# A change to a kernel

A Trainium2 kernel in Tile for eight cores. Each change is traced through the code before it is run; then its result is given, and at the end why.

## The reference

~~~python
import numpy as np
import jax
import jax.numpy as jnp
def _softmax(x, axis=-1):
    return jax.nn.softmax(x, axis=axis)
def _gelu(x):
    return jax.nn.gelu(x, approximate=True)
def _silu(x):
    return jax.nn.silu(x)
def _sigmoid(x):
    return jax.nn.sigmoid(x)
def _layernorm(x, axis=-1, eps=1e-05):
    m = jnp.mean(x, axis=axis, keepdims=True)
    v = jnp.var(x, axis=axis, keepdims=True)
    return (x - m) / jnp.sqrt(v + eps)
def _scatter_add(tgt, idx, src, axis=0):
    return tgt.at[idx].add(src)
def _segment_sum(src, seg, n):
    return jax.ops.segment_sum(src, seg, n)
kernel_name = 'mk_adj_resnorm_d1_adj_r2_06c082'
def setup_float32(seed: int=0):
    np.random.seed(seed)
    _w = jnp.asarray
    def _rec_inputs():
        import jax
        import jax.numpy as jnp
        _gk = jax.random.key(0)
        x = -0.0002928 + 1 * jax.random.normal(jax.random.fold_in(_gk, 1), (8, 2048, 128), jnp.float32)
        _a = jax.random.bernoulli(jax.random.fold_in(_gk, 2), 0.0078125, (8, 2048, 2048))
        _a = jnp.logical_or(_a, jnp.eye(2048, dtype=bool))
        _af = _a.astype(jnp.float32)
        _af = _af * jax.random.uniform(jax.random.fold_in(_gk, 3), (8, 2048, 2048), jnp.float32, 0.05, 1)
        adj = _af
        return (x, adj)
    x, adj = _rec_inputs()
    def _L0_gnn_setup():
        import jax, jax.numpy as jnp
        import numpy as np
        ALPHA = 0.2
        MLP_ALPHA = 0.01
        EPS = 1e-05
        def leaky(x, a):
            return jnp.where(x >= 0, x, a * x)
        key = jax.random.key(0)
        ks = jax.random.split(key, 12)
        B, N, FIN, FOUT, K = (4, 2048, 128, 128, 64)
        s = 0.05
        return {'h': jax.random.normal(ks[0], (B, N, FIN), jnp.float32), 'adj': jax.random.uniform(ks[1], (B, N, N), jnp.float32), 'W': jax.random.normal(ks[2], (FIN, FOUT), jnp.float32) * s, 'a': jax.random.normal(ks[3], (FOUT, 1), jnp.float32) * s, 'ln_g': jnp.ones((FOUT,), jnp.float32), 'ln_b': jnp.zeros((FOUT,), jnp.float32), 'W1': jax.random.normal(ks[4], (FOUT, FOUT), jnp.float32) * s, 'b1': jnp.zeros((FOUT,), jnp.float32), 'W2': jax.random.normal(ks[5], (FOUT, FOUT), jnp.float32) * s, 'b2': jnp.zeros((FOUT,), jnp.float32), 'W3': jax.random.normal(ks[6], (FOUT, FOUT), jnp.float32) * s, 'b3': jnp.zeros((FOUT,), jnp.float32), 'k': K}
    _L0_gnn_all = _L0_gnn_setup()
    _L0_gnn_in = {k: v for k, v in _L0_gnn_all.items() if k in ('W', 'a', 'ln_g', 'ln_b', 'W1', 'b1', 'W2', 'b2', 'W3', 'b3')}
    del _L0_gnn_all
    return {'x': x, 'adj': adj, 'L0_gnn_W': _L0_gnn_in['W'], 'L0_gnn_a': _L0_gnn_in['a'], 'L0_gnn_ln_g': _L0_gnn_in['ln_g'], 'L0_gnn_ln_b': _L0_gnn_in['ln_b'], 'L0_gnn_W1': _L0_gnn_in['W1'], 'L0_gnn_b1': _L0_gnn_in['b1'], 'L0_gnn_W2': _L0_gnn_in['W2'], 'L0_gnn_b2': _L0_gnn_in['b2'], 'L0_gnn_W3': _L0_gnn_in['W3'], 'L0_gnn_b3': _L0_gnn_in['b3']}
def reference_float32(x, adj, L0_gnn_W, L0_gnn_a, L0_gnn_ln_g, L0_gnn_ln_b, L0_gnn_W1, L0_gnn_b1, L0_gnn_W2, L0_gnn_b2, L0_gnn_W3, L0_gnn_b3):
    import jax
    import jax.numpy as jnp
    def _L0_gnn_ref(h, adj, W, a, ln_g, ln_b, W1, b1, W2, b2, W3, b3, k):
        import jax, jax.numpy as jnp
        import numpy as np
        ALPHA = 0.2
        MLP_ALPHA = 0.01
        EPS = 1e-05
        def leaky(x, a):
            return jnp.where(x >= 0, x, a * x)
        Wh = h @ W
        B, N, Fd = Wh.shape
        C = N // k
        Whc = Wh.reshape(B, C, k, Fd)
        e = leaky(jnp.squeeze(Whc @ a, -1), ALPHA)
        idx = jnp.arange(C)
        blocks = adj.reshape(B, C, k, C, k)[:, idx, :, idx, :]
        blocks = jnp.transpose(blocks, (1, 0, 2, 3))
        scores = jax.nn.softmax(blocks * e[..., :, None], axis=-1)
        out = jnp.einsum('bcij,bcjf->bcif', scores, Whc)
        y = leaky(out @ W1 + b1, MLP_ALPHA)
        y = leaky(y @ W2 + b2, MLP_ALPHA)
        y = y @ W3 + b3
        z = y + out
        mu = jnp.mean(z, axis=-1, keepdims=True)
        var = jnp.var(z, axis=-1, keepdims=True)
        z = (z - mu) / jnp.sqrt(var + EPS) * ln_g + ln_b
        return z.reshape(B, N, Fd)
    x = _layernorm(x + _L0_gnn_ref(x, adj, L0_gnn_W, L0_gnn_a, L0_gnn_ln_g, L0_gnn_ln_b, L0_gnn_W1, L0_gnn_b1, L0_gnn_W2, L0_gnn_b2, L0_gnn_W3, L0_gnn_b3, 64), axis=-1)
    return x
_drawn_inputs = setup_float32
def setup_float32(seed=0):
    import zlib
    import numpy as np
    out = dict(_drawn_inputs(seed))
    spreads = {'L0_gnn_ln_g': (1.0, 0.2),
     'L0_gnn_ln_b': (0.0, 0.1),
     'L0_gnn_b1': (0.0, 0.1),
     'L0_gnn_b2': (0.0, 0.1),
     'L0_gnn_b3': (0.0, 0.1)}
    factors = {'adj': 6.205, 'L0_gnn_a': 5.857}
    for name, (base, spread) in spreads.items():
        noise = np.random.default_rng([zlib.crc32(name.encode()), seed]).standard_normal(out[name].shape)
        drawn = base * np.exp(spread * noise) if base else spread * noise
        out[name] = jnp.asarray(drawn.astype(out[name].dtype))
    for name, factor in factors.items():
        out[name] = (out[name] * factor).astype(out[name].dtype)
    return out
def setup_inputs():
    return {k: jnp.asarray(v).astype(jnp.bfloat16) for k, v in setup_float32(0).items()}
def reference(**inputs):
    out = reference_float32(**{k: v.astype(jnp.float32) for k, v in inputs.items()})
    return jax.tree.map(lambda v: v.astype(jnp.bfloat16), out)
~~~

## The kernel

This version passes the check below.

~~~python
from concourse import bass, mybir
from concourse.libnrt import ArmIdentity, get_dma_mask_from_physical
BF = mybir.dt.bfloat16
F32 = mybir.dt.float32
ACTF = mybir.ActivationFunctionType
ALU = mybir.AluOpType
AX = mybir.AxisListType
ET = mybir.EngineType
SIZES = (4, 4, 4, 4)
STARTS = tuple(sum(SIZES[:c]) for c in range(len(SIZES)))
NCH = len(SIZES)
EPS = 1e-5
TAGS = {"A": 3, "Y": 3, "R": 2}
ARMS = [ArmIdentity(k, n=128) for k in range(128)]
BY_LOGICAL = {a.logical: a for a in ARMS}
def input_shard_spec():
    b = ("core_a", "core_b", "hbm")
    return {"x": (b, None, None), "adj": (b, None, None)}
def _ap(base, offset, dims):
    return bass.AP(tensor=base.tensor, offset=base.offset + offset, ap=dims)
def kernel(tc, ins, outs):
    nc = tc.nc
    x, adj, out = ins["x"], ins["adj"], outs[0]
    ab = adj[0, 0:1, 0:1]
    n0 = SIZES[0]
    n1 = SIZES[1]
    groups = ((0, n0), (n0, n1), (n0 + n1, 16 - n0 - n1))
    with tc.sbuf_pool(name="const", bufs=1) as cp, \
         tc.sbuf_pool(name="io", bufs=1) as io, \
         tc.sbuf_pool(name="work", bufs=2) as wk, \
         tc.psum_pool(name="ps", bufs=1) as ps:
        hng, adg, apg = [], [], []
        for g, (t0, n) in enumerate(groups):
            hng.append(io.tile([128, n, 128], BF, name=f"hn{g}"))
            adg.append(io.tile([128, n, 64], BF, name=f"ad{g}"))
            apg.append(io.tile([128, n, 128], BF, name=f"ap{g}"))
        def view(tiles, c):
            g = min(c, 2)
            t0 = STARTS[c] - groups[g][0]
            return tiles[g][:, t0:t0 + SIZES[c], :]
        xi = [io.tile([128, n, 128], BF, name=f"xi{c}") for c, n in enumerate(SIZES)]
        res = [io.tile([128, n, 128], BF, name=f"res{c}") for c, n in enumerate(SIZES)]
        recv = [io.tile([128, 7, n * 128], BF, name=f"recv{c}") for c, n in enumerate(SIZES)]
        ident = cp.tile([128, 128], BF, name="ident")
        nc.vector.memset(ident[:], 0.0)
        nc.gpsimd.affine_select(out=ident[:], in_=ident[:], compare_op=ALU.not_equal, fill=1.0, base=0,
                                pattern=[[-1, 128]], channel_multiplier=1)
        for t in apg:
            nc.vector.memset(t[:], 0.0)
        def load_h(g, eng):
            t0, n = groups[g]
            eng.dma_start(out=hng[g][:], in_=x[0, t0 * 128:(t0 + n) * 128, :].rearrange("(t p) f -> p t f", p=128))
        def load_adj(g, padded, eng):
            t0, n = groups[g]
            for h in range(2):
                src = _ap(ab, (2 * t0 + h) * 64 * 2049, [[2048, 64], [128 * 2049, n], [1, 64]])
                if padded:
                    dst = apg[g][h * 64:(h + 1) * 64, :, h * 64:(h + 1) * 64]
                else:
                    dst = adg[g][h * 64:(h + 1) * 64, :, :]
                eng.dma_start(out=dst, in_=src)
        def load_xi(c, eng):
            t0, n = STARTS[c], SIZES[c]
            eng.dma_start(out=xi[c][:], in_=x[0, t0 * 128:(t0 + n) * 128, :].rearrange("(p r) f -> p r f", p=128))
        wts = {n: cp.tile([128, 128], BF, name="w_" + n) for n in ("W", "W1", "W2", "W3")}
        arow = cp.tile([128, 128], BF, name="arow")
        gcol = cp.tile([128, 1], BF, name="gcol")
        brow = {n: cp.tile([128, 128], BF, name="row_" + n) for n in ("b1", "b2", "b3", "ln_b")}
        def load_row(t, src, eng):
            eng.dma_start(out=t[:], in_=_ap(src, 0, [[0, 128], [1, 128]]))
        load_h(0, nc.sync)
        nc.scalar.dma_start(out=wts["W"][:], in_=ins["L0_gnn_W"][:, :])
        load_row(arow, ins["L0_gnn_a"][0:1, 0:1], nc.scalar)
        load_adj(0, False, nc.sync)
        load_adj(0, True, nc.sync)
        nc.scalar.preload_act_table_set("natural_log_exp_and_others")
        for n in ("W1", "W2", "W3"):
            nc.gpsimd.dma_start(out=wts[n][:], in_=ins["L0_gnn_" + n][:, :])
        load_row(brow["ln_b"], ins["L0_gnn_ln_b"][0:1], nc.gpsimd)
        nc.gpsimd.dma_start(out=gcol[:], in_=ins["L0_gnn_ln_g"][:].rearrange("(p o) -> p o", o=1))
        for n in ("b1", "b2", "b3"):
            load_row(brow[n], ins["L0_gnn_" + n][0:1], nc.sync)
        for g in (1, 2):
            load_h(g, nc.sync)
            load_adj(g, False, nc.sync)
            load_adj(g, True, nc.sync)
            if g == 1:
                load_xi(0, nc.sync)
        for c in range(1, NCH):
            load_xi(c, nc.sync)
        epst = cp.tile([128, 1], F32, name="epst")
        nc.vector.memset(epst[:], EPS)
        bones = cp.tile([128, 128], BF, name="bones")
        nc.vector.memset(bones[:], 0.0)
        for h in range(2):
            nc.vector.memset(bones[h * 64:(h + 1) * 64, h * 64:(h + 1) * 64], 1.0)
        i2 = cp.tile([128, 64, 4], BF, name="i2")
        for h in range(2):
            sl = slice(h * 64, (h + 1) * 64)
            nc.vector.tensor_copy(i2[sl, :, :], ident[sl, sl].unsqueeze(2).to_broadcast([64, 64, 4]))
        cmat = cp.tile([128, 128], BF, name="cmat")
        nc.vector.tensor_scalar(cmat[:], ident[:], -1.0 / 128, None, ALU.add)
        pts = [cp.tile([128, 4, 128], BF, name=f"pt{i}") for i in range(2)]
        for t in pts:
            nc.vector.memset(t[:], 0.0)
        ones = cp.tile([128, 1], BF, name="ones")
        nc.vector.memset(ones[:], 1.0)
        i4 = cp.tile([128, 128, 4], BF, name="i4")
        nc.gpsimd.tensor_copy(i4[:], ident[:].unsqueeze(2).to_broadcast([128, 128, 4]))
        navg = cp.tile([128, 1], BF, name="navg")
        nc.vector.memset(navg[:], -1.0 / 128)
        avg = cp.tile([128, 1], BF, name="avg")
        nc.vector.memset(avg[:], 1.0 / 128)
        PE, ACT, DVE, POOL = "PE", "ACT", "DVE", "POOL"
        ops, by_name = [], {}
        def op(name, eng, dur, deps, fn, prio, alloc=None, frees=(), at=0.0):
            o = dict(name=name, eng=eng, dur=dur, deps=deps, fn=fn, prio=prio, alloc=alloc, frees=frees, at=at)
            ops.append(o)
            by_name[name] = o
        def act(cols, extra=0):
            return cols / 1.2 + 51 + extra
        def dve(cols, rate=0.96):
            return cols / rate + 69
        def pe(cols, k=1):
            return cols / 1.9 + 12 * k
        T = {}
        def psum(tag, shape, dt, name):
            return ps.tile(shape, dt, name=name, tag=tag, bufs=TAGS[tag])
        def prep_op(name, eng, pairs, deps, prio, scale=None, at=0.0, transpose=None):
            def f_mm():
                if transpose is not None:
                    p = psum("Y", [128, 128], BF, "prep_tp")
                    nc.tensor.transpose(p[:], transpose()[:], ident[:])
                else:
                    p = psum("Y", [128, 128], F32, "prep_ps")
                    for i, (l, r) in enumerate(pairs):
                        nc.tensor.matmul(p[:], T[l][:], T[r][:], start=(i == 0), stop=(i == len(pairs) - 1))
                T["ps_" + name] = p
            def f_keep():
                t = cp.tile([128, 128], BF, name=name)
                p = T["ps_" + name]
                if eng == ACT:
                    nc.scalar.activation(t[:], p[:], ACTF.Copy, scale=1.0 if scale is None else scale)
                elif scale is None:
                    nc.vector.tensor_copy(t[:], p[:])
                else:
                    nc.vector.tensor_scalar(t[:], p[:], scale, None, ALU.mult)
                T[name] = t
            op("ps_" + name, PE, 110 * max(1, len(pairs or ())), deps, f_mm, prio, alloc="Y", at=at)
            op(name, eng, act(128) if eng == ACT else dve(128), ["ps_" + name], f_keep, prio, frees=("ps_" + name,))
        T["W1"], T["W2"], T["W3"], T["C"], T["I"] = wts["W1"], wts["W2"], wts["W3"], cmat, ident
        T["b2"] = brow["b2"]
        def f_wprod():
            T["wprod"] = cp.tile([128, 128], F32, name="wprod")
            nc.vector.tensor_tensor(T["wprod"][:], wts["W"][:], arow[:], ALU.mult)
        def f_wa():
            T["wa"] = cp.tile([128, 1], BF, name="wa")
            with nc.allow_low_precision("bf16 attention vector"):
                nc.vector.tensor_reduce(T["wa"][:], T["wprod"][:], AX.X, ALU.add)
        op("wprod", DVE, 202, [], f_wprod, -2, at=3600)
        op("wa", DVE, 202, ["wprod"], f_wa, -2)
        prep_op("WT", ACT, None, [], 0.4, transpose=lambda: wts["W"], at=3300)
        prep_op("W1p", DVE, [("WT", "W1")], ["WT"], 0.4, at=4000)
        prep_op("W1pT", ACT, [("W1", "WT")], ["WT"], 0.5, scale=0.01, at=4000)
        prep_op("W12", DVE, [("W1pT", "W2")], ["W1pT"], 0.5, at=4900)
        prep_op("W2T", ACT, None, [], 0.5, transpose=lambda: wts["W2"], at=4900)
        prep_op("W3T", ACT, None, [], 0.5, transpose=lambda: wts["W3"], at=5400)
        prep_op("B1T", DVE, None, [], 0.5, transpose=lambda: brow["b1"], scale=0.01, at=5500)
        prep_op("B2", ACT, [("B1T", "W2"), ("I", "b2")], ["B1T"], 0.5, at=6000)
        prep_op("W3C", DVE, [("W3T", "C")], ["W3T"], 0.6)
        prep_op("W23", ACT, [("W2T", "W3C")], ["W2T", "W3C"], 0.6, scale=0.01)
        prep_op("WCt", DVE, [("WT", "C"), ("W1pT", "W23")], ["W23", "W1pT"], 0.6)
        prep_op("B2T", DVE, None, ["B2"], 0.6, transpose=lambda: T["B2"], scale=0.01)
        prep_op("B3T", ACT, None, [], 0.6, transpose=lambda: brow["b3"], at=6300)
        prep_op("B3", ACT, [("B3T", "C"), ("B2T", "W3C")], ["B3T", "B2T", "W3C"], 0.6)
        T["B1"] = brow["b1"]
        def f_dgg():
            gf = cp.tile([128, 1], F32, name="gf")
            nc.vector.tensor_copy(gf[:], gcol[:])
            T["dgg"] = cp.tile([128, 128], BF, name="dgg")
            nc.vector.tensor_scalar(T["dgg"][:], cmat[:], gf[:, 0:1], None, ALU.mult)
        op("dgg", DVE, 400, [], f_dgg, 0.7, at=6500)
        def f_lnbc():
            lsum = cp.tile([128, 1], F32, name="lsum")
            nc.vector.tensor_reduce(lsum[:], brow["ln_b"][:], AX.X, ALU.add)
            lmean = cp.tile([128, 1], F32, name="lmean")
            nc.vector.tensor_scalar(lmean[:], lsum[:], -1.0 / 128, None, ALU.mult)
            T["lnbc"] = cp.tile([128, 128], BF, name="lnbc")
            nc.vector.tensor_scalar(T["lnbc"][:], brow["ln_b"][:], lmean[:, 0:1], None, ALU.add)
        op("lnbc", DVE, 700, [], f_lnbc, 0.45, at=6000)
        def tiny(shape, name, dt=F32):
            return wk.tile(shape, dt, name=name, tag=name, bufs=3)
        def big(shape, name, bufs=2, dt=BF):
            return wk.tile(shape, dt, name=name, tag=name, bufs=bufs)
        def add_chunk(c):
            n = SIZES[c]
            N = n * 128
            K = {}
            g = min(c, 2)
            hn, ad, apd = view(hng, c), view(adg, c), view(apg, c)
            t_h = (2900, 7000, 9500)[g]
            t_a = (4000, 8200, 11500)[g]
            t_x = 8500 if c == 0 else 12000 + 500 * c
            pa, pb, pc = c + 0.3, c, c - 0.2
            def o(name, eng, dur, deps, prio, alloc=None, frees=(), at=0.0):
                def deco(fn):
                    def q(d):
                        return d[1:] if d[0] == "!" else f"{d}.{c}"
                    op(f"{name}.{c}", eng, dur, [q(d) for d in deps], fn, prio, alloc, [q(d) for d in frees], at)
                return deco
            @o("amx", DVE, dve(64 * n), [], pa, at=t_a)
            def _():
                K["am"] = tiny([128, 2, n], "am")
                nc.vector.tensor_reduce(K["am"][:, 0, :], ad, AX.X, ALU.max)
            @o("amn", DVE, dve(64 * n), ["amx"], pa, at=t_a)
            def _():
                nc.vector.tensor_reduce(K["am"][:, 1, :], ad, AX.X, ALU.min)
            @o("htp", PE, pe(N), [], pa, alloc="A", at=t_h)
            def _():
                K["ht_ps"] = psum("A", [128, N], BF, "ht_ps")
                for m in range(n):
                    nc.tensor.transpose(K["ht_ps"][:, m * 128:(m + 1) * 128], hn[:, m, :], ident[:])
            @o("ht", ACT, act(N), ["htp"], pa, frees=["htp"])
            def _():
                K["ht"] = big([128, N], "ht")
                nc.scalar.copy(K["ht"][:], K["ht_ps"][:])
            @o("ex", PE, 2 * n * 32, ["ht", "!wa"], pa, alloc="A")
            def _():
                K["ex"] = psum("A", [128, 2, n], F32, "ex_ps")
                for m in range(n):
                    nc.tensor.matmul(K["ex"][:, 0, m:m + 1], K["ht"][:, m * 128:(m + 1) * 128], T["wa"][:], start=True, stop=True)
                hv = K["ht"][:].rearrange("k (p r) -> k r p", r=n)
                for r in range(n):
                    nc.tensor.matmul(K["ex"][:, 1, r:r + 1], hv[:, r, :], navg[:], start=True, stop=True)
            @o("e2", DVE, 70, ["ex"], pa)
            def _():
                K["e2"] = tiny([128, n], "e2")
                nc.vector.tensor_scalar(K["e2"][:], K["ex"][:, 0, :], 0.2, None, ALU.mult)
            @o("el", DVE, 73, ["e2"], pa, frees=["ex"])
            def _():
                K["el"] = tiny([128, n], "el", BF)
                nc.vector.tensor_tensor(K["el"][:], K["ex"][:, 0, :], K["e2"][:], ALU.max)
            @o("em", DVE, 77, ["el", "amn"], pa)
            def _():
                K["em"] = tiny([128, 2, n], "em")
                nc.vector.scalar_tensor_tensor(K["em"][:], K["am"][:], -1.0, K["el"][:].unsqueeze(1).to_broadcast([128, 2, n]), ALU.mult, ALU.mult)
            @o("de", DVE, dve(64 * n, 1.92), ["el"], pa)
            def _():
                K["de"] = big([128, 64, n], "de")
                nc.vector.tensor_tensor(K["de"][:], i2[:, :, 0:n], K["el"][:].unsqueeze(1).to_broadcast([128, 64, n]), ALU.mult)
            @o("nm", DVE, 73, ["em"], pa)
            def _():
                K["nm"] = tiny([128, n], "nm", BF)
                nc.vector.tensor_tensor(K["nm"][:], K["em"][:, 0, :], K["em"][:, 1, :], ALU.min)
            @o("dm", DVE, dve(64 * n, 1.92), ["nm"], pa)
            def _():
                K["dm"] = big([128, 64, n], "dm")
                nc.vector.tensor_tensor(K["dm"][:], i2[:, :, 0:n], K["nm"][:].unsqueeze(1).to_broadcast([128, 64, n]), ALU.mult)
            @o("nx", ACT, 54, ["ex"], pa + 0.2, frees=["ex"])
            def _():
                K["nx"] = tiny([128, n], "nx")
                nc.scalar.copy(K["nx"][:], K["ex"][:, 1, :])
            @o("s1", PE, pe(64 * n, n), ["de"], pa, alloc="A")
            def _():
                K["s"] = psum("A", [128, n, 64], F32, "s_ps")
                for m in range(n):
                    nc.tensor.matmul(K["s"][:, m, :], apd[:, m, :], K["de"][:, :, m], start=(m == 0), stop=False)
            @o("s2", PE, pe(64 * n, n), ["dm", "s1"], pa)
            def _():
                for m in range(n):
                    nc.tensor.matmul(K["s"][:, m, :], bones[:], K["dm"][:, :, m], start=False, stop=(m == n - 1))
            @o("exp", ACT, 2 * act(64 * n), ["s2"], pa, frees=["s1"])
            def _():
                pt = pts[c % len(pts)]
                for h in range(2):
                    sl = slice(h * 64, (h + 1) * 64)
                    nc.scalar.activation(pt[sl, 0:n, sl], K["s"][sl], ACTF.Exp)
                K["PT"] = pt[:, 0:n, :].rearrange("k m c -> k (m c)")
            @o("g", PE, pe(N, n), ["exp"], pa, alloc="A")
            def _():
                K["g"] = psum("A", [128, N], F32, "g_ps")
                for m in range(n):
                    nc.tensor.matmul(K["g"][:, m * 128:(m + 1) * 128], hn[:, m, :], K["PT"][:, m * 128:(m + 1) * 128], start=True, stop=True)
            @o("GT", ACT, act(N), ["g"], pa, frees=["g"])
            def _():
                K["GT"] = big([128, N], "GT")
                nc.scalar.copy(K["GT"][:], K["g"][:])
            @o("d", PE, n * 32, ["exp"], pa + 0.2, alloc="A")
            def _():
                K["d"] = psum("A", [128, n], F32, "d_ps")
                pv = K["PT"].rearrange("k (p r) -> k r p", r=n)
                for r in range(n):
                    nc.tensor.matmul(K["d"][:, r:r + 1], pv[:, r, :], ones[:], start=True, stop=True)
            @o("eps2", ACT, 54, ["d"], pa + 0.2, frees=["d"])
            def _():
                K["eps2"] = tiny([128, n], "eps2")
                nc.scalar.activation(K["eps2"][:], K["d"][:], ACTF.Square, scale=float(EPS ** 0.5))
            @o("xpb", POOL, 1105 * n / 4, ["!lnbc"], pa, at=t_x)
            def _():
                K["xpb"] = big([128, n, 128], "xpb", 3)
                nc.gpsimd.tensor_tensor(K["xpb"][:], xi[c][:], T["lnbc"][:].unsqueeze(1).to_broadcast([128, n, 128]), ALU.add)
            @o("xpc", POOL, 1000 * n / 4, ["xpb", "nx"], pa)
            def _():
                K["xpc"] = big([128, n, 128], "xpc", 3)
                nc.gpsimd.tensor_tensor(K["xpc"][:], K["xpb"][:], K["nx"][:].unsqueeze(2).to_broadcast([128, n, 128]), ALU.add)
            def chain(key, first, *pairs):
                if first:
                    K[key] = psum("Y", [128, N], F32, key)
                for i, (l, r, last) in enumerate(pairs):
                    nc.tensor.matmul(K[key][:], T[l][:], r, start=(first and i == 0), stop=last)
            @o("y1a", PE, pe(N), ["exp"], pb, alloc="Y")
            def _():
                chain("y1p", True, ("B1", K["PT"], False))
            @o("y1b", PE, pe(N), ["y1a", "GT", "!W1p"], pb)
            def _():
                chain("y1p", False, ("W1p", K["GT"][:], True))
            @o("y1", ACT, act(N), ["y1b"], pb, frees=["y1a"])
            def _():
                K["y1"] = big([128, N], "y1")
                nc.scalar.activation(K["y1"][:], K["y1p"][:], ACTF.Relu, scale=0.99)
            @o("y2a", PE, pe(2 * N), ["y1b", "!W12", "!B2"], pb, alloc="Y")
            def _():
                chain("y2p", True, ("B2", K["PT"], False), ("W12", K["GT"][:], False))
            @o("y2b", PE, pe(N), ["y2a", "y1"], pb)
            def _():
                chain("y2p", False, ("W2", K["y1"][:], True))
            @o("y2", ACT, act(N), ["y2b"], pb, frees=["y2a"])
            def _():
                K["y2"] = big([128, N], "y2")
                nc.scalar.activation(K["y2"][:], K["y2p"][:], ACTF.Relu, scale=0.99)
            @o("za", PE, pe(3 * N), ["y2b", "!W23", "!WCt", "!B3", "y1"], pb, alloc="Y")
            def _():
                chain("zp", True, ("B3", K["PT"], False), ("WCt", K["GT"][:], False), ("W23", K["y1"][:], False))
            @o("zb", PE, pe(N), ["za", "y2"], pb)
            def _():
                chain("zp", False, ("W3C", K["y2"][:], True))
            @o("zc", ACT, act(N), ["zb"], pb, frees=["za"])
            def _():
                K["zc"] = big([128, N], "zc")
                nc.scalar.copy(K["zc"][:], K["zp"][:])
            @o("sq", DVE, dve(N, 1.92), ["zc"], pc)
            def _():
                K["sq"] = big([128, N], "sq")
                nc.vector.tensor_tensor(K["sq"][:], K["zc"][:], K["zc"][:], ALU.mult)
            @o("ra", PE, pe(N, n), ["zc", "!dgg"], pc, alloc="R")
            def _():
                K["r"] = psum("R", [128, n, 128], F32, "r_ps")
                zv = K["zc"][:].rearrange("f (p r) -> f r p", r=n)
                for r in range(n):
                    nc.tensor.matmul(K["r"][:, r, :], zv[:, r, :], T["dgg"][:], start=(r == 0), stop=False)
            @o("v", PE, n * 32, ["sq"], pc, alloc="A")
            def _():
                K["v"] = psum("A", [128, n], F32, "v_ps")
                sqv = K["sq"][:].rearrange("f (p r) -> f r p", r=n)
                for r in range(n):
                    nc.tensor.matmul(K["v"][:, r:r + 1], sqv[:, r, :], avg[:], start=True, stop=True)
            @o("va", DVE, 73, ["v", "eps2"], pc, frees=["v"])
            def _():
                K["va"] = tiny([128, n], "va")
                nc.vector.tensor_tensor(K["va"][:], K["v"][:], K["eps2"][:], ALU.add)
            @o("lv", ACT, 97, ["va"], pc)
            def _():
                K["lv"] = tiny([128, n], "lv")
                nc.scalar.activation(K["lv"][:], K["va"][:], ACTF.Ln)
            @o("std", ACT, 97, ["lv"], pc)
            def _():
                K["std"] = tiny([128, n], "std", BF)
                nc.scalar.activation(K["std"][:], K["lv"][:], ACTF.Exp, scale=0.5)
            @o("ve", DVE, 71, ["va"], pc)
            def _():
                K["ve"] = tiny([128, n], "ve")
                nc.vector.tensor_scalar(K["ve"][:], K["va"][:], EPS, None, ALU.mult)
            @o("dg", DVE, dve(N, 1.92), ["std"], pc)
            def _():
                K["dg"] = big([128, 128, n], "dg")
                nc.vector.tensor_tensor(K["dg"][:], i4[:, :, 0:n], K["std"][:].unsqueeze(1).to_broadcast([128, 128, n]), ALU.mult)
            @o("rb", PE, pe(N, n), ["dg", "xpc", "ra"], pc)
            def _():
                for r in range(n):
                    nc.tensor.matmul(K["r"][:, r, :], K["dg"][:, :, r], K["xpc"][:, r, :], start=False, stop=(r == n - 1))
            @o("bn", DVE, 200 * n, ["rb"], pc)
            def _():
                K["st"] = tiny([128, n, 6], "st")
                for r in range(n):
                    nc.vector.bn_stats(K["st"][:, r, :], K["r"][:, r, :])
            @o("ag", DVE, 75 * n, ["bn"], pc)
            def _():
                K["mv"] = tiny([128, n, 2], "mv")
                for r in range(n):
                    nc.vector.bn_aggr(K["mv"][:, r, :], K["st"][:, r, :])
            @o("s0", DVE, 73, ["ag", "ve"], pc)
            def _():
                K["s0"] = tiny([128, n], "s0")
                nc.vector.tensor_tensor(K["s0"][:], K["mv"][:, :, 1], K["ve"][:], ALU.add)
            @o("ls", ACT, 97, ["s0"], pc)
            def _():
                K["ls"] = tiny([128, n], "ls")
                nc.scalar.activation(K["ls"][:], K["s0"][:], ACTF.Ln)
            @o("sc", ACT, 97, ["ls"], pc)
            def _():
                K["sc"] = tiny([128, n], "sc")
                nc.scalar.activation(K["sc"][:], K["ls"][:], ACTF.Exp, scale=-0.5)
            @o("f", DVE, dve(N), ["sc"], pc, frees=["ra"])
            def _():
                nc.vector.tensor_tensor(res[c][:], K["r"][:], K["sc"][:].unsqueeze(2).to_broadcast([128, n, 128]), ALU.mult)
            @o("send", POOL, 1200, ["f"], pc)
            def _():
                send(c)
        def send(c):
            n = SIZES[c]
            for arm in tc.SwitchCoreId([ET.Pool, ET.SP], n=128):
                rank = arm.logical % 8
                base = arm.logical - rank
                if rank:
                    dst = BY_LOGICAL[base]
                    mask = get_dma_mask_from_physical(arm.pa.phys, dst.pa.phys)
                    cc.remote_dma(recv[c][:, rank - 1, :], res[c][:].rearrange("p r f -> p (r f)"),
                                  remote_sem=cc.sems[c], pid=dst.pa.pnc, routing_id=dst.pa.rid,
                                  dma_engine_mask=mask)
                else:
                    if c == 0:
                        cc.wait_entry_barrier(synchronizes=[])
                    total = 0
                    for i in range(1, 8):
                        src = BY_LOGICAL[base + i]
                        total += get_dma_mask_from_physical(src.pa.phys, arm.pa.phys).bit_count()
                    cc.wait_inc(cc.sems[c], total, acquire=[recv[c][:]])
                    t0 = STARTS[c]
                    o = out[:, t0 * 128:(t0 + n) * 128, :].rearrange("b (p r) f -> p b (r f)", r=n)
                    nc.sync.dma_start(out=o[:, 0, :], in_=res[c][:].rearrange("p r f -> p (r f)"))
                    nc.sync.dma_start(out=o[:, 1:8, :], in_=recv[c][:])
        for c in range(NCH):
            add_chunk(c)
        def schedule():
            hop = {PE: 190, ACT: 150, DVE: 130, POOL: 150}
            free = {PE: 0.0, ACT: 2900.0, DVE: 2500.0, POOL: 6700.0}
            end, order = {}, []
            allocs = {t: [] for t in TAGS}
            readers = {}
            for o in ops:
                for f in o["frees"]:
                    readers.setdefault(f, []).append(o["name"])
            todo = list(ops)
            while todo:
                best = None
                for i, o in enumerate(todo):
                    if any(d not in end for d in o["deps"]):
                        continue
                    t = max([o["at"], free[o["eng"]]] + [end[d] + (hop[by_name[d]["eng"]] if by_name[d]["eng"] != PE or o["eng"] != PE else 0)
                                                         for d in o["deps"]])
                    if o["alloc"]:
                        done = allocs[o["alloc"]]
                        if len(done) >= TAGS[o["alloc"]]:
                            prev = readers[done[-TAGS[o["alloc"]]]]
                            if any(r not in end for r in prev):
                                continue
                            t = max([t] + [end[r] + hop[by_name[r]["eng"]] for r in prev])
                    key = (t, o["prio"], i)
                    if best is None or key < best[0]:
                        best = (key, o)
                (t, _, _), o = best
                end[o["name"]] = t + o["dur"]
                free[o["eng"]] = t + o["dur"]
                if o["alloc"]:
                    allocs[o["alloc"]].append(o["name"])
                order.append(o)
                todo.remove(o)
            return order
        with tc.collective(replica_groups=[list(range(8))], shared_outs=[t[:] for t in recv], sems=NCH) as cc:
            with tc.manual_schedule(engines={ET.PE, ET.Activation, ET.DVE, ET.Pool}):
                for o in schedule():
                    o["fn"]()
~~~

## The check

Each version is built for the chip and then run in the instruction-level simulator with its race detector on. The run must end, and the outputs must be finite and agree with the reference within bounds. A version can fail by a data race, a semaphore race, a deadlock, NaN or inf, wrong values, a read of memory that it has not written, or a refusal by the build. The simulator fills memory that was never written with NaN and refuses most reads of bytes that still belong to an earlier tile. Tile gives a tile its slot at its first write; tiles of one tag take their slots in the order in which the code first writes them, while other ready work may be reordered; a deadlock over slots is found when the kernel is built.

## Change 1, to the kernel above

~~~diff
--- before.py
+++ after.py
@@ -6,7 +6,7 @@
 ALU = mybir.AluOpType
 AX = mybir.AxisListType
 ET = mybir.EngineType
-SIZES = (4, 4, 4, 4)
+SIZES = (2, 4, 4, 4, 2)
 STARTS = tuple(sum(SIZES[:c]) for c in range(len(SIZES)))
 NCH = len(SIZES)
 EPS = 1e-5
@@ -45,8 +45,9 @@
         nc.vector.memset(ident[:], 0.0)
         nc.gpsimd.affine_select(out=ident[:], in_=ident[:], compare_op=ALU.not_equal, fill=1.0, base=0,
                                 pattern=[[-1, 128]], channel_multiplier=1)
-        for t in apg:
-            nc.vector.memset(t[:], 0.0)
+        nc.vector.memset(apg[0][:], 0.0)
+        wz = cp.tile([128, 512], BF, name="wz")
+        nc.vector.memset(wz[:], 0.0)
         def load_h(g, eng):
             t0, n = groups[g]
             eng.dma_start(out=hng[g][:], in_=x[0, t0 * 128:(t0 + n) * 128, :].rearrange("(t p) f -> p t f", p=128))
@@ -88,29 +89,29 @@
                 load_xi(0, nc.sync)
         for c in range(1, NCH):
             load_xi(c, nc.sync)
-        epst = cp.tile([128, 1], F32, name="epst")
-        nc.vector.memset(epst[:], EPS)
         bones = cp.tile([128, 128], BF, name="bones")
         nc.vector.memset(bones[:], 0.0)
         for h in range(2):
             nc.vector.memset(bones[h * 64:(h + 1) * 64, h * 64:(h + 1) * 64], 1.0)
+        ones = cp.tile([128, 1], BF, name="ones")
+        nc.vector.memset(ones[:], 1.0)
+        navg = cp.tile([128, 1], BF, name="navg")
+        nc.vector.memset(navg[:], -1.0 / 128)
+        avg = cp.tile([128, 1], BF, name="avg")
+        nc.vector.memset(avg[:], 1.0 / 128)
+        pts = [cp.tile([128, 4, 128], BF, name=f"pt{i}") for i in range(2)]
+        nc.vector.memset(pts[0][:], 0.0)
         i2 = cp.tile([128, 64, 4], BF, name="i2")
         for h in range(2):
             sl = slice(h * 64, (h + 1) * 64)
             nc.vector.tensor_copy(i2[sl, :, :], ident[sl, sl].unsqueeze(2).to_broadcast([64, 64, 4]))
         cmat = cp.tile([128, 128], BF, name="cmat")
         nc.vector.tensor_scalar(cmat[:], ident[:], -1.0 / 128, None, ALU.add)
-        pts = [cp.tile([128, 4, 128], BF, name=f"pt{i}") for i in range(2)]
-        for t in pts:
-            nc.vector.memset(t[:], 0.0)
-        ones = cp.tile([128, 1], BF, name="ones")
-        nc.vector.memset(ones[:], 1.0)
         i4 = cp.tile([128, 128, 4], BF, name="i4")
         nc.gpsimd.tensor_copy(i4[:], ident[:].unsqueeze(2).to_broadcast([128, 128, 4]))
-        navg = cp.tile([128, 1], BF, name="navg")
-        nc.vector.memset(navg[:], -1.0 / 128)
-        avg = cp.tile([128, 1], BF, name="avg")
-        nc.vector.memset(avg[:], 1.0 / 128)
+        nc.gpsimd.memset(pts[1][:], 0.0)
+        for t in apg[1:]:
+            nc.gpsimd.memset(t[:], 0.0)
         PE, ACT, DVE, POOL = "PE", "ACT", "DVE", "POOL"
         ops, by_name = [], {}
         def op(name, eng, dur, deps, fn, prio, alloc=None, frees=(), at=0.0):
@@ -157,7 +158,7 @@
             T["wa"] = cp.tile([128, 1], BF, name="wa")
             with nc.allow_low_precision("bf16 attention vector"):
                 nc.vector.tensor_reduce(T["wa"][:], T["wprod"][:], AX.X, ALU.add)
-        op("wprod", DVE, 202, [], f_wprod, -2, at=3600)
+        op("wprod", DVE, 202, [], f_wprod, -2, at=3580)
         op("wa", DVE, 202, ["wprod"], f_wa, -2)
         prep_op("WT", ACT, None, [], 0.4, transpose=lambda: wts["W"], at=3300)
         prep_op("W1p", DVE, [("WT", "W1")], ["WT"], 0.4, at=4000)
@@ -198,9 +199,9 @@
             K = {}
             g = min(c, 2)
             hn, ad, apd = view(hng, c), view(adg, c), view(apg, c)
-            t_h = (2900, 7000, 9500)[g]
-            t_a = (4000, 8200, 11500)[g]
-            t_x = 8500 if c == 0 else 12000 + 500 * c
+            t_h = (2650, 7050, 10900)[g]
+            t_a = (3950, 8000, 11700)[g]
+            t_x = 9400 if c == 0 else 12200 + 450 * c
             pa, pb, pc = c + 0.3, c, c - 0.2
             def o(name, eng, dur, deps, prio, alloc=None, frees=(), at=0.0):
                 def deco(fn):
@@ -431,9 +432,18 @@
                     nc.sync.dma_start(out=o[:, 1:8, :], in_=recv[c][:])
         for c in range(NCH):
             add_chunk(c)
+        fill = ps.tile([128, 512], F32, name="fill", tag="R", bufs=TAGS["R"])
+        def filler(gap):
+            def fn():
+                left = gap * 0.75 - 40
+                while left > 110:
+                    w = min(512, int(left * 1.2) // 64 * 64)
+                    nc.tensor.matmul(fill[:, 0:w], wz[:, 0:128], wz[:, 0:w], start=True, stop=True)
+                    left -= w / 1.2
+            return dict(fn=fn)
         def schedule():
             hop = {PE: 190, ACT: 150, DVE: 130, POOL: 150}
-            free = {PE: 0.0, ACT: 2900.0, DVE: 2500.0, POOL: 6700.0}
+            free = {PE: 500.0, ACT: 2900.0, DVE: 3000.0, POOL: 6500.0}
             end, order = {}, []
             allocs = {t: [] for t in TAGS}
             readers = {}
@@ -442,7 +452,7 @@
                     readers.setdefault(f, []).append(o["name"])
             todo = list(ops)
             while todo:
-                best = None
+                cand = []
                 for i, o in enumerate(todo):
                     if any(d not in end for d in o["deps"]):
                         continue
@@ -455,12 +465,14 @@
                             if any(r not in end for r in prev):
                                 continue
                             t = max([t] + [end[r] + hop[by_name[r]["eng"]] for r in prev])
-                    key = (t, o["prio"], i)
-                    if best is None or key < best[0]:
-                        best = (key, o)
-                (t, _, _), o = best
+                    cand.append((t, o["prio"], i, o))
+                t0 = min(c[0] for c in cand)
+                t, _, _, o = min((c for c in cand if c[0] <= t0 + 80), key=lambda c: c[1:3])
+                e = o["eng"]
+                if e == PE and t < 12000 and t - free[PE] > 150:
+                    order.append(filler(t - free[PE]))
                 end[o["name"]] = t + o["dur"]
-                free[o["eng"]] = t + o["dur"]
+                free[e] = t + o["dur"]
                 if o["alloc"]:
                     allocs[o["alloc"]].append(o["name"])
                 order.append(o)
~~~

### Trace

1. The diff, hunk by hunk.
 - `SIZES = (2, 4, 4, 4, 2)`: five chunks; reshapes `groups`, `hng`, `adg`, `apg`, `xi`, `res`, `recv` and the semaphore count.
 - The loop zeroing every `apg` tile becomes `nc.vector.memset(apg[0][:], 0.0)`, plus a new tile `wz` [128,512] BF with its memset.
 - Constants are reordered, `epst` is removed, `pts[1]` and `apg[1:]` are zeroed by `nc.gpsimd.memset` after `i4`.
 - `wprod` and the times `t_h`, `t_a`, `t_x` change.
 - New PSUM tile `fill` under tag `R`, with a `filler` of dummy matmuls.
 - `schedule()`: new `free` values, choice by priority within 80, fillers appended for PE gaps.

2. Shapes. `STARTS` = (0, 2, 6, 10, 14) and `groups` = ((0,2),(2,4),(6,10)). `view` for c=0 takes group 0 at 0:2; c=1 takes group 1 at 0:4; c=2 takes group 2 at 6-6=0, so 0:4; c=3 takes 4:8; c=4 takes 8:10. All 16 row tiles are covered and no index leaves a tile. `xi[c]` loads rows `t0*128` to `(t0+n)*128`, ending at 2048. This closes.

3. Collective. `sems=NCH` gives 5, and `shared_outs` lists five `recv` tiles. `cc.sems[c]` is indexed 0 to 4, each used by one chunk and waited once with its own `total`. No count is shared between chunks. The entry barrier still stands at c=0, whose `send.0` comes first by its dependency on `f.0`.

4. `wz` and `fill`. Who writes `wz` before the first filler? `nc.vector.memset(wz[:], 0.0)` covers all 512 columns under that name. `wz[:, 0:128]` is a [128,128] bf16 stationary operand, and `fill[:, 0:w]` with w at most 512 F32 is one 2 KiB bank. In the first gap PE stands at 500 and `htp.0` at 2650: `left` = 2150*0.75-40 = 1572, so w = 512, 512, 512, then 1572-1280=292 leaves w = 320, then 25 ends the loop. For `left` just above 110, w is 128, never zero. Operands are legal.

5. Does `fill` wedge tag `R`? Banks are 3+3+2 = 8 and `fill` shares the two `R` slots, which `schedule()` does not count. `fill` takes a slot first, `ra.0` the other, and `ra.1` needs one of the two released: `ra.0`'s tile after `f.0`, or `fill`, whose release follows the last filler. Fillers are emitted only for t < 12000. Chunk 1 has `t_a` 8000: two reductions of 336, the small vector ops, `exp.1` near 10400, `GT.1` near 11600, then `y1`, `y2`, `zb` and `zc`. `ra.1` therefore falls well beyond 12000, after every filler. No cycle here. The bank is later reused by `ra` with `start=(r == 0)`; the Trainium skill (PSUM) says such a first matmul clears the bank's bits over the quadrants it writes, so stale filler zeros do no harm.

6. The moved constants. `bones`, `ones`, `navg`, `avg`, `i2`, `cmat` and `i4` each keep a writer before their first use in the op list. Removing `epst` touches no reader, since no printed line uses that name. `pts[1]` is zeroed on GpSimd in SBUF, before the ops that call `exp.1`. The engine may write SBUF. This part closes.

7. The moved `apg` memsets. Which comes first in the code, the load or the clear? The load loop is
 `for g in (1, 2): ... load_adj(g, True, nc.sync)`,
 and with `padded` true it writes `dst = apg[g][h * 64:(h + 1) * 64, :, h * 64:(h + 1) * 64]`. For g=1, h=0 this is `apg[1][0:64, 0:4, 0:64]`; h=1 writes `apg[1][64:128, 0:4, 64:128]`. For g=2 the same diagonal blocks over ten tiles are filled.
 The old memset loop stood above the `load_adj` definition, so the clear preceded the load. Now `for t in apg[1:]: nc.gpsimd.memset(t[:], 0.0)` stands after the loads, after `i4`. It covers the whole of `apg[1]` and `apg[2]`, diagonal blocks included.

8. Does tracking restore the old order? The accesses overlap on one tile, so the dependency is write after write in code order: the memset waits for the two DMAs into that tile and then clears. No later line loads `apg[1]` or `apg[2]` again. There is no race, because the order is enforced, but it is the wrong order. `apg[0]` is safe: its memset remains before `load_adj(0, True, nc.sync)`.

9. Effect downstream. For chunks 1 to 4, `s1` computes `nc.tensor.matmul(K["s"][:, m, :], apd[:, m, :], K["de"][:, :, m], ...)` with `apd` all zero, so its contribution is 0. `s2` then adds only the terms from `dm`, the negated row maximum. `amx` and `amn` still read `adg`, which was loaded properly. `exp` yields exp(nm) for every key of a row instead of exp(a·e + nm). Each softmax row is uniform over its 64 keys, so `g`, `d`, `zc` and the result follow plain block averages. The reference has the adjacency times `e`, with a diagonal always present and the factors 6.205 and 5.857, so the weights are far from uniform. Everything stays finite: the exponent is not positive, `d` is positive and the variance path has its eps terms. 14 of 16 row tiles are affected on every core.

10. Another place: `pts[c % len(pts)]` with five chunks. `exp.4` writes `pts[0]` while `y2a.2` and `za.2` still read chunk 2's `K["PT"]` from it. Chunks 2, 3 and 4 now share group 2 and its times. Could `exp.4` be emitted before `za.2`? After `exp.2`, `za.2` needs `g`, `GT`, `y1b`, `y1` and `y2b`, about 2666 with hops, whereas `exp.4` waits mainly on vector work; a rough hand schedule puts `exp.4` near 17700 and `za.2` near 19000. In that order `za.2` reads the probabilities of chunk 4 in slots 0:2. This is likely but depends on the emitted order; it too gives finite wrong numbers.

11. `schedule()` itself. `cand` could be empty only if slot readers were circular. `A` readers need no `Y` slot, `y2a` and `za` allocate only after their weights exist, and `va` needs `eps2`, whose `d` is ready long before `v`. Priority ties are broken by the unique `i`. No stall is seen there.

12. Weighing. The clear of `apg[1]` and `apg[2]` after their loads is certain under every schedule, raises no build or memory complaint, and leaves finite values. The `pts` reuse is a second, probable fault of the same kind. The forecast is a run that ends, with outputs that miss the reference by far more than rounding.

Verdict before the run: it gives wrong values (chance of passing: 2 in 100).

### Result

The version gave wrong values.

~~~text
AssertionError: relative error 4.522427e-01 > 2e-2
assert 0.45224272627786394 < 0.02
~~~

## Trying a fix

Steps 7 to 9 found it: clearing `apg[1:]` after its loads flattens the softmax in chunks 1 to 4, likely giving the message's error 0.4522 against 2e-2. The clear must precede those loads. Step 10's possible reuse of `pts[0]` is mended too, with one tile per chunk.

~~~diff
--- before.py
+++ after.py
@@ -82,4 +82,6 @@
         for n in ("b1", "b2", "b3"):
             load_row(brow[n], ins["L0_gnn_" + n][0:1], nc.sync)
+        for t in apg[1:]:
+            nc.gpsimd.memset(t[:], 0.0)
         for g in (1, 2):
             load_h(g, nc.sync)
@@ -100,5 +102,5 @@
         avg = cp.tile([128, 1], BF, name="avg")
         nc.vector.memset(avg[:], 1.0 / 128)
-        pts = [cp.tile([128, 4, 128], BF, name=f"pt{i}") for i in range(2)]
+        pts = [cp.tile([128, 4, 128], BF, name=f"pt{i}") for i in range(NCH)]
         nc.vector.memset(pts[0][:], 0.0)
         i2 = cp.tile([128, 64, 4], BF, name="i2")
@@ -110,6 +112,5 @@
         i4 = cp.tile([128, 128, 4], BF, name="i4")
         nc.gpsimd.tensor_copy(i4[:], ident[:].unsqueeze(2).to_broadcast([128, 128, 4]))
-        nc.gpsimd.memset(pts[1][:], 0.0)
-        for t in apg[1:]:
+        for t in pts[1:]:
             nc.gpsimd.memset(t[:], 0.0)
         PE, ACT, DVE, POOL = "PE", "ACT", "DVE", "POOL"
~~~

The diagonal blocks now land on cleared tiles and stay there. Five `pts` tiles remove every overwrite of probabilities that a later `za` still reads. They add 3 KiB per partition, which the printed tiles leave room for. The emitted order of the operations is unchanged and the version already built, so a slot deadlock is unlikely. The remaining risk is another numerical or race fault hidden by the large error. Chance of passing: 90 in 100.

The patched version passed the check.

The run confirms that the patched version passes; it was not run on a chip. The patch cures the fault and keeps the clears on GpSimd, giving up only their place after `i4`: the padded loads of groups 1 and 2 now wait for them. The separate `pts` tiles were not tested alone, so neither the need for them nor step 10's order is proven. The code shows no further place to mend.

## Why change 1 failed

The deciding rule is that a clear must precede the load into the same bytes. It comes from the code: the overlap is a write after write, which Tile orders as the code is written, so no race is reported and the last writer wins. In the kernel before the change the loop over all of `apg` stood above the loads. A chip would be harmed too, since the generated order itself destroys the data (not run).

The trace in hindsight. The forecast was right, by the real cause. Steps 7 and 8 decided it: loads first, clear later, order enforced; step 9 carried it to finite wrong numbers.

Step 3 gives a false reason: "`send.0` comes first by its dependency on `f.0`". `send.1` depends only on `f.1`, so that dependency orders nothing between chunks; the order comes from `schedule()`.

Step 10's second fault rested on a rough hand schedule. Its 2666 recounts correctly. The patched version gives each chunk its own `pts` tile, so its pass does not show whether the failing version emitted `exp.4` before `za.2`. Step 5's times were estimates too, and the passing build shows no deadlock over tag `R`.

To carry over. When a memset of a tile is moved to another engine or place, check that it still stands before every write of the same bytes whose data is read later: Tile keeps the written order, so a late clear erases the data without any race report.
